# A change to a kernel

A Trainium2 kernel in raw Bass. Each change is traced through the code before it is run; then its result is given, and at the end why.

## The inputs

From the reference program:

~~~python
kernel_name = 'mk_gnn_preln_d2_gnn_r8_1e8d78'
~~~

The reference program's inputs, by name, type and shape:

~~~text
x: float32 [3750, 256]
src: int32 [120000]
dst: int32 [120000]
edge_type_8: int32 [120000]
L0_gnn_conv_weights: float32 [8, 4, 256, 64]
L0_gnn_attn_l: float32 [8, 4, 64]
L0_gnn_attn_r: float32 [8, 4, 64]
L0_gnn_h_bias: float32 [256]
L1_gnn_basis: float32 [4, 256, 256]
L1_gnn_comp: float32 [8, 4]
L1_gnn_loop_w: float32 [256, 256]
L1_gnn_h_bias: float32 [256]
L1_gnn_ln_gamma: float32 [256]
L1_gnn_ln_beta: float32 [256]
~~~

## The kernel

This version passes the check below. Parts that the changes do not touch are left out, as marked.

~~~python
from contextlib import ExitStack
import concourse.bass as bass
import numpy as np
from concourse import mybir
N, E, D, NREL, NH, HD = 3750, 120000, 256, 8, 4, 64
NB = 30
TAIL = N - (NB - 1) * 128
PAIRS = (E + NB * 255) // 256
CH = 2 * PAIRS
G = 32
KT = -(-CH // 128)
PAD = KT * 128 - CH
GROUPS = [(PAD, G - PAD)] + [(k, G) for k in range(G, KT * 128, G)]
SLOTS = E // 128 + NB
TWOS = (SLOTS - NB) // 2 * 2
END1 = G + TWOS
# ... lines 17 to 22 stand in the diff
PARTS = (slice(0, 112), slice(112, ER))
EP = E + 128
ROW0 = D + NH
WIDE = NREL * (ROW0 + NH)
CW = 424
FAR = 1048576.0
NEG = -1e30
CUT = 1e31
BIG = float(2.0**100)
F32, I32, BF16, FR = mybir.dt.float32, mybir.dt.int32, mybir.dt.bfloat16, mybir.dt.float32r
UPPER = -4096
ND = 5
CUTS = 15
SIGNS = 21
TURN = 25
EASED = 15
ALU = mybir.AluOpType
ACT = mybir.ActivationFunctionType
AX = mybir.AxisListType.X
VE, SE, SYE = mybir.EngineType.DVE, mybir.EngineType.Activation, mybir.EngineType.SP
def program(nc, x, src, dst, et, w0, al, ar, hb0, basis, comp, loopw, hb1, gam, bet, out):
    tab0 = nc.dram_tensor("tab0", [NB * 128 * NREL, ROW0], F32).ap()
    tab1 = nc.dram_tensor("tab1", [NB * 128 * NREL, D], F32).ap()
    w1d = nc.dram_tensor("w1d", [128, 2, 2048], F32).ap()
    xn = nc.dram_tensor("xn", [NB, 128, D], F32).ap()
    tab1p = tab1.rearrange("(q r) f -> q (r f)", r=NREL)
    sdst = nc.dram_tensor("sdst", [EP, 1], F32).ap()
    skey = nc.dram_tensor("skey", [EP, 1], F32).ap()
    okey = nc.dram_tensor("okey", [E], F32).ap()
    place = nc.dram_tensor("place", [N, 1], F32).ap()
    dlt = nc.dram_tensor("dlt", [KT * 128, 128], BF16).ap()
    typ = nc.dram_tensor("typ", [KT * 128, 128], BF16).ap()
    qd = nc.dram_tensor("qd", [KT * 128, 127], F32).ap()
    maskd = nc.dram_tensor("maskd", [6, KT, 4, 4, G], F32).ap()
    rtot = nc.dram_tensor("rtot", [ER], F32).ap()
    ctx = ExitStack()
    with ctx:
        def sb(name, shape, dt=F32):
            return ctx.enter_context(nc.sbuf_tensor(name, shape, dt))
        def sem(name):
            return ctx.enter_context(nc.semaphore(name))
        def over(name, shape, dt, at):
# ... lines 65 to 68 left out
        ACC = sb("ACC", [128, NB * ROW0])
        z_at = nc.sbuf_base
        Z = sb("Z", [128, 2 * G * ROW0])
# ... lines 72 to 79 left out
        OHZ = sb("OHZ", [128, 2 * G * 128])
        OH = OHZ.rearrange("p (s k d) -> p s k d", s=2, d=128)
        ERB = ACC[:, 6656:6656 + NB * 32]
        DLB = OHZ[:, G * 128:].bitcast(BF16).rearrange("p (s k e) -> p s k e", s=2, e=128)
# ... lines 84 to 98 left out
        IDX = sb("IDX", [128, 130])
        before, ident, after = IDX[:, 0:128], IDX[:, 1:129], IDX[:, 2:130]
# ... lines 101 to 120 left out
        MT = ACC[:, 5632:7680]
# ... lines 122 to 156 left out
        ERG = sb("ERG", [128, G // 2, 96], BF16)
# ... lines 158 to 170 left out
        EV = sb("EV", [128, G * 4])
        E2 = sb("E2", [128, G * 4])
# ... lines 173 to 201 left out
        PB = [ctx.enter_context(nc.psum_tensor(f"PB{i}", [128, 512], F32)) for i in range(8)]
# ... lines 203 to 205 left out
        def sort_if_needed(e):
# ... lines 207 to 212 left out
            def chain(s, base):
                done = [0]
                def link(ins):
                    ins.then_inc(s, 1)
                    done[0] += 1
                    hold(s, base + done[0])
                return link, done
# ... lines 220 to 225 left out
            def piece(i, second):
                link, done = chain(q_c[second], i * (28 if second else 26))
                e.dma_start(di, dst[bass.ds(i * ER, ER)].rearrange("(p o) -> p o", o=1)).then_inc(q_l[second], 16)
                e.dma_start(dr, dst[bass.ds(i * ER, ER)].rearrange("(o q) -> o q", o=1).to_broadcast([ER, ER]))\
                    .then_inc(q_l[second], 16)
                if second:
                    e.dma_start(key, okey[bass.ds(i * ER, ER)].rearrange("(p o) -> p o", o=1)).then_inc(q_l[second], 16)
                hold(q_l[second], (i + 1) * (48 if second else 32))
                e.indirect_dma_start(cnt, None, place, bass.IndirectOffsetOnAxis(ap=di, axis=0)).then_inc(q_g[second], 16)
# ... lines 235 to 247 left out
                e.indirect_dma_start(place, bass.IndirectOffsetOnAxis(ap=qn[:, 0:1], axis=0), new, None,
                                     bounds_check=N - 1, oob_is_err=False).then_inc(q_s[second], 16)
                if second:
                    link(e.tensor_tensor(pos, cnt, rank, ALU.add))
                    link(e.tensor_copy(qn[:, 1:2], pos))
                    at = bass.IndirectOffsetOnAxis(ap=qn[:, 1:2], axis=0)
# ... lines 254 to 257 left out
                assert done[0] == (28 if second else 26), done
            with e.If(e.value_load(flag[0:1, 0:1], min_val=0, max_val=E) > 0):
                link, done = chain(q_a, 0)
# ... lines 261 to 302 left out
        s_sr, s_pair, s_add, s_acc, s_o1, s_ge, s_pl = (
            sem(f"s_{n}") for n in ("sr", "pair", "add", "acc", "o1", "ge", "pl"))
# ... lines 305 to 330 left out
        NG = len(GROUPS)
# ... lines 332 to 334 left out
        NPAIR = CH // 2
        NUNIT = len(UNITS)
# ... lines 337 to 350 left out
        def pair_no(g, q):
            return (GROUPS[g][0] - PAD) // 2 + q
        def units_before(k):
            return sum(a < k for a, n in UNITS)
        def units_of(g):
            k0, n = GROUPS1[g]
            return range(units_before(k0), units_before(k0 + n))
# ... lines 358 to 363 left out
        def scored(g, half):
            return sum(halves(i) for i in range(g)) + half + 1
        def all_scored(g):
            return scored(g, halves(g) - 1)
        def mask_loads(g):
            return 1 if GROUPS[g][1] == G else 4
# ... lines 370 to 377 left out
        def landed(layer, g, k):
            if layer == 0:
                return d_fe[g % 2][0], sum(16 * GROUPS[i][1] for i in range(g % 2, g + 1, 2))
            before = sum(16 * GROUPS[i][1] for i in range(g % 2, NG, 2)) if k == 0 else 0
            return d_fe[g % 2][k], before + sum(16 * (part(i, c) == k) for i in range(g % 2, g + 1, 2) for c in range(GROUPS1[i][1])
                                               if not absent(GROUPS1[i][0] + c))
        def part(g, c):
            return c // 4 if g == len(GROUPS1) - 1 else c // 8
        def absent(k):
            return k < UNITS[0][0]
        def rows0(g):
            return FE[:, g % 2, 0:GROUPS[g][1], :]
        def rows1(g, k):
            return FE[:, g % 2, k, 0:D]
        def added_by(g):
            return NPAIR + units_before(GROUPS1[g][0] + GROUPS1[g][1])
        def finished_in(g):
            return g - 4
        def product_of(r, j):
            return 5 * NB + (5 * r if r < finished_in(NG - 1) else 4 * r + finished_in(NG - 1)) + j + 1
        def own_product(r):
            return product_of(r, 4) if r < finished_in(NG - 1) else product_of(NB, 0) + r - finished_in(NG - 1)
        def moved(r, j):
            return 3 * NB + 4 * r + j + 1
        LATE = finished_in(NG - 1)
        def flip_bank(r):
            return PB[4 if r >= LATE else 1]
        def quarter_bank(r, j):
            return PB[2 + j % 2 if r >= LATE else (0, 6, 7, 1)[j]]
        def own_bank(r):
            return PB[2 + r - LATE if r >= LATE else 0]
        def flipped(r):
            return HTL[max(r - LATE, 0)]
        def block_rows(e, engine, r, t):
            if r == NB - 1:
                return t[full:full + min(128, t.shape[0] - full)]
            at = nc.values_load_multi_w_load_instructions(
                nbi[0:1, r:r + 1], engines=[engine], min_val=0, max_val=(NB - 2) * 128, skip_runtime_bounds_check_because=
                "the table of ranks holds the numbers of blocks 0 to NB - 2, times 128")[1]
            return t[bass.ds(at[0], 128)]
        class Order:
            def __init__(self, own):
                self.own, self.count, self.past = own, {}, []
            def of(self, s=None):
                s = s or self.own
                self.count[s.num] = n = self.count.get(s.num, 0) + 1
                self.past = [(s, n), *self.past[:1]]
                return s, 1
            def last(self, k=1):
                return self.past[k - 1]
        def head_rows(n):
            return (lambda t: t.rearrange("p (h k) -> p h k", h=4),
# ... lines 430 to 438 stand in the diff
            return t.rearrange("p (r f) -> p r f", f=D)
        def heads(t):
            return t[:, :, 0:NREL * ROW0].rearrange("p c (r f) -> p c r f", f=ROW0)[:, :, :, D:ROW0]
        def stores(b):
            return 16 * (b // 2)
        def by_chunk(t):
            return t.rearrange("(t p) -> p t", p=128)
        ctx.enter_context(nc.allow_non_contiguous_dma(reason="columns of at most 125 words"))
        block = ctx.enter_context(nc.Block())
        @block.sync
        def _(sp):
            def load_x(i):
                a, b = XS[i]
                sp.dma_start(X[:, a:b, :], x[a * 128:b * 128, :].rearrange("(b p) f -> p b f", p=128)).then_inc(d_x[i], 16)
            load_x(0)
            for j in range(4):
                n = slice(512 * j, 512 * j + 512)
                sp.dma_start(W0[:, :, n], w0.rearrange("(c p) n -> p c n", p=128)[:, :, n]).then_inc(d_w[j], 16)
            load_x(1)
            for a, t in enumerate((al, ar)):
                sp.dma_start(ALR[a], t.rearrange("(o r) h d -> o (r h d)", o=1).to_broadcast([128, 2048])).then_inc(d_a[a], 16)
            def load_behind(b):
                if b == 0:
                    load_x(2)
                if b == 1:
                    for p in PARTS:
                        sp.dma_start(DN.bitcast(I32)[p, :], dst.rearrange("(p c) -> p c", c=EC)[p, :]).then_inc(d_e[0], 16)
                        sp.dma_start(SN.bitcast(I32)[p, :], src.rearrange("(p c) -> p c", c=EC)[p, :]).then_inc(d_e[1], 16)
                if b == 2:
                    for p in PARTS:
                        sp.dma_start(TN.bitcast(I32)[p, :], et.rearrange("(p c) -> p c", c=EC)[p, :]).then_inc(d_e[3], 16)
                if b in (4, 8):
                    load_x(3 + b // 8)
                if b == 9:
                    sp.dma_start(X[0:TAIL, NB - 1, :], x[full:N, :]).then_inc(d_x[5], 16)
                if b in (16, 28):
                    c = b // 28
                    sp.wait_ge(s_w1p, c + 1)
                    sp.dma_start(w1d[:, c, :], (PRD, W0[:, 0, :])[c]).then_inc(d_w1, 16)
            to = tab0.rearrange("(b p r) f -> b p r f", p=128, r=NREL)
            for b in range(NB):
                if b == ND - 1:
# ... lines 481 to 500 left out
                width = D if b < ND else ROW0
                sp.dma_start(to[b][:, :, 0:width], ST[:, b % 2, :, 0:width]).then_inc(d_tab[b % 2], 16)
# ... lines 503 to 524 left out
            def load_targets(g):
                k0, n = GROUPS[g]
                sp.dma_start(DLB[:, g % 2, 0:n, :].rearrange("p k e -> p (k e)"),
                             dlt[k0:k0 + n, :].rearrange("(o k) e -> o (k e)", o=1).to_broadcast([128, n * 128])
                             ).then_inc(d_dlb[g % 2], 16)
            def load_types(g):
                k0, n = GROUPS[g]
                a = -(-n // 8)
                sp.dma_start(TY[0:32 * a, g % 2, 0:128 * n // a],
                             typ[k0:k0 + n, :].rearrange("(a k) e -> a (k e)", a=a).unsqueeze(1).to_broadcast([a, 32, 128 * n // a])
                             ).then_inc(d_ty[g % 2], 16)
            def load_masks(g):
                k0, n = GROUPS[g]
                w = 4 // mask_loads(g)
                for h in range(0, 4, w):
                    sp.dma_start(MK[:, :, n * h:n * h + n * w],
                                 maskd[:, k0 // 128, k0 % 128 // G, h:h + w, k0 % G:k0 % G + n].rearrange("(o i) h k -> o i (h k)", o=1)).then_inc(d_gm, 16)
            def load_steps(g):
                k0, n = GROUPS[g]
                sp.dma_start(QQ[0:4 * n, 1:128],
                             qd[k0:k0 + n, :].unsqueeze(0).to_broadcast([4, n, 127])).then_inc(d_gq, 16)
# ... lines 546 to 623 left out
        def _(pool):
# ... lines 625 to 655 left out
                pool.wait_ge(d_a[c], 16)
            for i in range(8):
                a, c, u = i // 4, i // 2 % 2, i % 2
                n = slice(1024 * u, 1024 * u + 1024)
                if i > 1:
                    pool.wait_ge(s_fr, i - 1)
                pool.tensor_tensor(PRD[:, n], W0[:, c, n], ALR[a][:, n], ALU.mult).then_inc(*o.of(s_fm))
            pool.wait_ge(d_b, 32)
            pool.wait_ge(d_m, 16)
            pool.wait_ge(s_wh, 8)
            pool.wait_ge(s_fr, 8)
            def relation_weights(c, relations):
                for r in relations:
                    w = (PRD, W0[:, 0, :])[c][:, 256 * r:256 * r + 256]
                    pool.tensor_scalar(w, BAS[:, c, 0, :], cmp_[:, 4 * r:4 * r + 1], None, ALU.mult).then_inc(*o.of())
                    for b in range(1, 4):
                        pool.wait_ge(*o.last())
                        pool.tensor_scalar(MT[:, 512:768], BAS[:, c, b, :], cmp_[:, 4 * r + b:4 * r + b + 1],
                                           None, ALU.mult).then_inc(*o.of())
                        pool.wait_ge(*o.last())
                        pool.tensor_tensor(w, w, MT[:, 512:768], ALU.add).then_inc(
                            *o.of(s_w1p if r == NREL - 1 and b == 3 else None))
            relation_weights(0, range(NREL))
            relation_weights(1, range(3))
            pool.wait_ge(s_flag, 1)
            pool.wait_ge(d_key, 8 * 16)
            sort_if_needed(pool)
            relation_weights(1, range(3, 5))
            pool.wait_ge(s_off, 1)
            for t in range(KT):
                at = bass.IndirectOffsetOnAxis(ap=offi[:, t:t + 1], axis=0)
                pool.indirect_dma_start(TD[:, t, :], None, sdst, at).then_inc(d_off, 16)
                pool.indirect_dma_start(TK[:, t, :], None, skey, at).then_inc(d_off, 16)
            relation_weights(1, range(5, NREL))
            def fetch(layer, g, tab, width):
                k0, n = (GROUPS, GROUPS1)[layer][g]
                for k in range(n):
                    if layer == 0 and g >= 2:
                        if k % 4 == 0:
                            pool.wait_ge(s_pair, min(pair_no(g - 2, k // 2 + 2), pair_no(g - 1, 0)))
                        if k == 4:
                            pool.wait_ge(s_es, g)
# ... lines 698 to 704 stand in the diff
                    to = FE[:, g % 2, k, 0:width] if layer else rows0(g)[:, k, :]
                    pool.indirect_dma_start(to, None, tab, at).then_inc(d_fe[g % 2][part(g, k) * layer], 16)
            pool.wait_ge(s_mm, 5 * NB)
            pool.wait_ge(s_ev, 3 * NB)
            pool.wait_ge(s_kt, VISITS)
            pool.wait_ge(d_el, 16 * ND)
            pool.wait_ge(d_w1, 32)
            for i in range(2):
                pool.wait_ge(d_tab[i], 16 * (NB // 2 + 2 * i))
            for g in range(NG):
                fetch(0, g, tab0, ROW0)
            pool.wait_ge(s_es, NG)
            for t in range(KT):
                at = bass.IndirectOffsetOnAxis(ap=offi1[:, t:t + 1], axis=0)
                pool.indirect_dma_start(TD[:, t, :], None, sdst, at).then_inc(d_off, 16)
                pool.indirect_dma_start(ERM[:, 128 * t:128 * t + 128], None, skey, at).then_inc(d_off, 16)
            pool.wait_ge(d_off, 16 * 4 * KT)
            pool.tensor_tensor(TD[:, :, :], TD[:, :, :], lo1[:, :].unsqueeze(2).to_broadcast([128, KT, 128]),
                               ALU.subtract).then_inc(*o.of(s_loc))
            for j in range(4):
                pool.wait_ge(d_st[j], 16 * NB)
            pool.wait_ge(s_ki, 2)
            for g in range(len(GROUPS1)):
                fetch(1, g, tab1, D)
        @block.vector
        def _(dv):
            o = Order(o_dve)
            dv.memset(X[:, NB - 1, :], 0.0).then_inc(*o.of(s_zero))
            dv.memset(nxi[:, :], 1 << 20).then_inc(*o.of(s_zero))
            dv.wait_ge(s_const, 1)
            dv.tensor_copy(idb[:, :], ident[:, :]).then_inc(*o.of())
            dv.tensor_copy(pid[:, 0:1], kid[:, 0:1]).then_inc(*o.of())
            dv.wait_ge(*o.last())
            dv.tensor_scalar(pid[:, 1:2], pid[:, 0:1], 28, 2, ALU.bitwise_and, ALU.logical_shift_right).then_inc(*o.of())
            dv.wait_ge(*o.last())
            dv.tensor_scalar(pid[:, 0:1], pid[:, 0:1], 99, None, ALU.bitwise_and).then_inc(*o.of())
            dv.wait_ge(*o.last())
            dv.tensor_copy(own[:, :], pid[:, :]).then_inc(*o.of())
            dv.wait_ge(*o.last())
            dv.tensor_scalar(pick[:, :], key16[:, :], own[:, 0:1], None, ALU.is_equal).then_inc(*o.of(s_pick))
            def norm_scale(a, b, no):
                dv.wait_ge(*o.last())
# ... lines 747 to 800 left out
            def units_first():
# ... lines 802 to 818 left out
                on(dv.tensor_scalar(end61[:, twos], inc[:, :], float(G), None, ALU.add))
                on(dv.tensor_tensor(nbf[:, :], inc[:, :], bse[:, :], ALU.subtract))
                on(dv.tensor_scalar(bse[:, :], bse[:, :], float(G), None, ALU.add))
# ... lines 822 to 828 left out
                for i, end in ((0, UNITS[0][0]), (NB + 1, G), (ENT - 1, FAR)):
# ... lines 830 to 870 left out
                on(dv.tensor_scalar(unit_at[:, 64:64 + G], PB[5][0:KT, 384:384 + G], float(ROW0), None, ALU.mult))
# ... lines 872 to 921 left out
            def edge_counts():
# ... lines 923 to 930 left out
                dv.tensor_scalar(i, i, G - 1, None, ALU.bitwise_and).then_inc(*o.of())
# ... lines 932 to 936 left out
                dv.tensor_scalar(MC[:, 1, :], MA[:, 1, :], G - 1.0, None, ALU.is_lt).then_inc(*o.of())
# ... lines 938 to 1031 left out
            def masks():
# ... lines 1033 to 1067 left out
                dv.tensor_copy(MR, PB[5][0:48, 384:512].rearrange("p (g k) -> p g k", g=4).unsqueeze(2)
                               .to_broadcast([48, 4, 4, G])).then_inc(*o.of(s_mr))
# ... lines 1070 to 1113 left out
                    last_columns(b)
                elif b == ND - 1:
                    for k in range(ND):
                        last_columns(k)
                if b == 3:
                    first_norm(3)
                elif b > 3 and b + 5 < NB:
                    first_stats(b + 5)
                if b > 3 and b % 3 == 0 and b + 3 < NB:
                    norm_scale(b + 3, b + 6, 4 + (b - 3) // 3)
                if b >= ND - 1:
                    next(counts, None)
            for _ in counts:
                pass
            masks()
            dv.wait_ge(s_tl, NB)
            for i in range(3):
                dv.wait_ge(*o.last())
                dv.tensor_copy(ER3[:, i, :], ERB).then_inc(*o.of(s_er if i == 2 else None))
                if i < 2:
                    dv.wait_ge(*o.last())
                    dv.tensor_tensor(ERB, ERB, ER3[:, i, :], ALU.subtract).then_inc(*o.of())
            dv.wait_ge(s_mm, 5 * NB)
            dv.wait_ge(s_hi, NB)
            dv.wait_ge(s_w1p, 2)
            dv.wait_ge(*o.last())
            dv.memset(ACC[:, :], 0.0).then_inc(*o.of(s_acc))
            places = {}
            def load_places(g):
                k0, n = GROUPS[g]
                at = nc.values_load_multi_w_load_instructions(
                    b260[k0 // 128:k0 // 128 + 1, k0 % 128 // 2:(k0 % 128 + n) // 2], engines=[VE],
                    min_val=0, max_val=(NB - 1) * ROW0, skip_runtime_bounds_check_because=
                    "the number of the block is clamped to NB - 1 on the chip")[1]
                for i, v in enumerate(at):
                    places[pair_no(g, i)] = v
            def load_units(units):
                k0, n = UNITS[units[0]]
                a = k0 % 128 // 2 if n == 2 else 64 + k0
                at = nc.values_load_multi_w_load_instructions(
                    unit_at[k0 // 128:k0 // 128 + 1, a:a + len(units)], engines=[VE],
                    min_val=0, max_val=(NB - 1) * ROW0, skip_runtime_bounds_check_because=
# ... lines 1156 to 1166 stand in the diff
                dv.wait_ge(d_ty[g % 2], 16 * (g // 2 + 1))
                for i in range(0, 128 * min(n, 8), 512):
                    dv.wait_ge(s_sc, scored(g, i // 512))
                    dv.scalar_tensor_tensor(ERM[0:rows_, i:i + min(512, 2 * w - i)], TY[0:rows_, g % 2, i:i + min(512, 2 * w - i)], own[0:rows_, 1:2],
                                            PB[2 + i // 512][0:rows_, 0:min(512, 2 * w - i)], ALU.is_equal, ALU.mult).then_inc(*o.of(s_ty))
            def onehot0(g, c):
                k0, n = GROUPS[g]
                w = min(8, n - c)
                if g and g < NG - 1:
                    dv.wait_ge(s_pair, min(pair_no(g - 1, c // 2 + 4), pair_no(g, 0)))
                dv.tensor_tensor(OH[:, slot0(g), c:c + w, :], DL[:, k0 + c:k0 + c + w].unsqueeze(2).to_broadcast([128, w, 128]),
                                 (iob[:, :] if c and g == NG - 1 else lanes).unsqueeze(1).to_broadcast([128, w, 128]), ALU.is_equal).then_inc(*o.of(s_oh))
            def scale_rows(g, c):
                s, n = g % 2, GROUPS[g][1]
                w = min(8, n - c)
                f = rows0(g)[:, c:c + w, 0:D].rearrange("p k (h d) -> p k h d", h=4)
                weights = PB[5][:, 256:256 + 4 * n].rearrange("p (h k) -> p k h", h=4)[:, c:c + w, :]
                dv.wait_ge(*o.last(2))
                dv.tensor_tensor(f, f, weights.unsqueeze(3).to_broadcast([128, w, 4, HD]),
                                 ALU.mult).then_inc(*o.of(s_sr))
            def attend(g):
                k0, n = GROUPS[g]
                R, s = 4 * n, g % 2
                hk, first, final = head_rows(n)
                et_, etr = PB[4][0:R, 0:128], PB[4][0:R, 127::-1]
                qf, qb = QQ[0:R, 0:128], QQ[0:R, 128:0:-1]
                ga, gb, mf, mb, co, gr = (MK[:, i, 0:R] for i in range(6))
                dv.wait_ge(*landed(0, g, 0))
                dv.wait_ge(s_es, g + 1)
                dv.tensor_tensor(EV[:, 0:R].rearrange("p (h k) -> p k h", h=4), rows0(g)[:, :, D:ROW0],
                                 PB[4][:, 128:128 + R].rearrange("p (k h) -> p k h", h=4), ALU.add).then_inc(*o.of())
                dv.wait_ge(*o.last())
                dv.scalar_tensor_tensor(E2[:, 0:R], EV[:, 0:R], 0.2, EV[:, 0:R], ALU.mult, ALU.max).then_inc(*o.of(s_e2))
                dv.wait_ge(d_gm, 16 * sum(mask_loads(i) for i in range(g + 1)))
                dv.tensor_tensor(cgv, first(mf), sp4[:, :], ALU.add).then_inc(*o.of())
                dv.wait_ge(*o.last(2))
                dv.tensor_tensor(g0, first(gr), sp4[:, :], ALU.add).then_inc(*o.of())
                dv.wait_ge(*o.last(2))
                dv.memset(final(CF[:, 1, 0:R]), -CUT).then_inc(*o.of())
                yield
                dv.wait_ge(d_gq, 16 * (g + 1))
                dv.wait_ge(s_et, g + 1)
# ... lines 1209 to 1267 left out
            def rescale(g):
                at = places[pair_no(g, 0)]
                a = ACC[:, bass.ds(at, D)].rearrange("p (h d) -> p h d", h=4)
                den = ACC[:, bass.ds(dv.snap(at + D, min_val=D, max_val=(NB - 1) * ROW0 + D), 4)]
# ... lines 1272 to 1275 left out
            def finish(r):
                s = r % 2
                no = FIN + r
                a = ACC[:, ROW0 * r:ROW0 * r + D].rearrange("p (h d) -> p h d", h=4)
                sums = H0[:, 0, :]
                dv.wait_ge(*o.last())
                dv.tensor_scalar(dn4[:, s, :], ACC[:, ROW0 * r + D:ROW0 * (r + 1)], 1e-30, None, ALU.max).then_inc(*o.of())
                dv.wait_ge(*o.last())
                dv.reciprocal(rc4[:, s, :], dn4[:, s, :]).then_inc(*o.of())
                dv.wait_ge(*o.last())
                dv.tensor_tensor(sums.rearrange("p (h d) -> p h d", h=4), a,
                                 rc4[:, s, :].unsqueeze(2).to_broadcast([128, 4, HD]), ALU.mult).then_inc(*o.of())
                if r == 0:
                    dv.wait_ge(d_hb, 16)
                dv.wait_ge(*o.last())
                dv.tensor_tensor(sums, sums, HB0[:, :], ALU.add).then_inc(*o.of())
                dv.wait_ge(d_xb[s], 16 * (r // 2 + 1))
                dv.wait_ge(*o.last())
                dv.tensor_tensor(XB[:, s, :], XB[:, s, :], sums, ALU.add).then_inc(*o.of(s_xn))
                dv.wait_ge(*o.last())
                dv.bn_stats(st6[:, r, :], XB[:, s, :]).then_inc(*o.of())
                dv.wait_ge(*o.last())
                dv.bn_aggr(mv[:, r, :], st6[:, r, :]).then_inc(*o.of())
                dv.wait_ge(*o.last())
                dv.tensor_scalar(ve[:, r:r + 1], mv[:, r:r + 1, 1], 1e-5, None, ALU.add).then_inc(*o.of(s_ve))
                yield
                dv.wait_ge(s_sd, no)
                dv.reciprocal(rs[:, r:r + 1], sd[:, r:r + 1]).then_inc(*o.of())
                dv.wait_ge(*o.last())
                dv.scalar_tensor_tensor(nmr[:, r:r + 1], mv[:, r:r + 1, 0], -1.0, rs[:, r:r + 1], ALU.mult,
                                        ALU.mult).then_inc(*o.of(s_nm))
            lanes, shift, gamma = PB[5][:, 384:512], PB[0][:, 0:256], PB[5][:, 0:256]
            dv.wait_ge(*o.last())
            dv.tensor_copy(lanes, iob[:, :]).then_inc(*o.of())
            dv.wait_ge(*o.last())
            types(0)
            load_places(0)
            onehot0(0, 0)
            for g in range(NG):
                k0, n = GROUPS[g]
                q0 = pair_no(g, 0)
                begun, before = (added_ahead(g - 1), GROUPS[g - 1][1] // 2) if g else (0, 0)
                steps = attend(g)
                next(steps)
                next(steps)
                if g == NG - 1:
# ... lines 1322 to 1338 stand in the diff
                if g + 1 < NG:
                    next(norm, None)
                for c in range(8, n, 8):
                    scale_rows(g, c)
                    if c == 8 and g + 1 < NG:
# ... lines 1344 to 1352 stand in the diff
                    for c in range(8, n, 8):
                        onehot0(g, c)
                    onehot0(g + 1, 0)
                    load_places(g + 1)
                if g == NG - 2:
# ... lines 1358 to 1367 stand in the diff
                for _ in finish(r):
                    pass
            for i in range(2):
                dv.wait_ge(s_pt, VISITS + i + 1)
                dv.tensor_copy(KI[:, 512 * i:512 * i + 512], PB[6 + i][:, :]).then_inc(*o.of(s_ki))
# ... lines 1373 to 1379 stand in the diff
            dv.wait_ge(*o.last())
            dv.wait_ge(s_kt, VISITS + 2)
            dv.tensor_copy(lanes, iob[:, :]).then_inc(*o.of())
            dv.tensor_copy(shift, rows[:, 3, :]).then_inc(*o.of())
            dv.tensor_copy(gamma, rows[:, 2, :]).then_inc(*o.of())
            dv.wait_ge(*o.last())
            onehot(0)
            onehot(1)
            def stats(a, b):
                for r in range(a, b):
                    dv.wait_ge(s_ge, r + 1)
                    dv.wait_ge(*o.last())
                    dv.bn_stats(st6[:, r, :], ACC[:, ROW0 * r:ROW0 * r + D]).then_inc(*o.of())
                    dv.wait_ge(*o.last())
                    dv.bn_aggr(mv[:, r, :], st6[:, r, :]).then_inc(*o.of())
                dv.wait_ge(*o.last())
                dv.tensor_scalar(ve[:, a:b], mv[:, a:b, 1], 1e-5, None, ALU.add).then_inc(*o.of(s_ve))
            def scaled(a, b, no):
                dv.wait_ge(s_sd, no)
                dv.wait_ge(*o.last())
                dv.reciprocal(rs[:, a:b], sd[:, a:b]).then_inc(*o.of())
                for r in range(a, b):
                    t = ACC[:, ROW0 * r:ROW0 * r + D]
                    dv.wait_ge(*o.last())
                    dv.scalar_tensor_tensor(t, t, mv[:, r, 0:1], gamma, ALU.subtract, ALU.mult).then_inc(*o.of())
                    dv.wait_ge(*o.last())
                    dv.scalar_tensor_tensor(X[:, r, :], t, rs[:, r:r + 1], X[:, r, :], ALU.mult, ALU.add).then_inc(*o.of(s_pl))
            dv.wait_ge(s_own, NB)
            for g in range(len(GROUPS1)):
                units = units_of(g)
# ... lines 1410 to 1416 stand in the diff
                    dv.tensor_tensor(X[:, g, :], X[:, g, :], shift, ALU.add).then_inc(*o.of())
                if g + 2 < len(GROUPS1):
                    onehot(g + 2)
                for i, (a, b, ready, at, then) in enumerate(ENDS):
                    if g == then:
                        scaled(a, b, FIN + NB + i)
                    if g == at:
                        stats(a, b)
            for i, (a, b, ready, at, then) in enumerate(ENDS):
                if at is None:
                    stats(a, b)
                if then is None:
                    scaled(a, b, FIN + NB + i)
        @block.scalar
        def _(ac):
            o = Order(o_act)
            def root(a, b, no):
                ac.wait_ge(s_ve, no)
                ac.activation(sd[:, a:b], ve[:, a:b], ACT.Sqrt).then_inc(*o.of(s_sd))
            def relu(b):
                ac.wait_ge(s_nm, norm_of(b))
                if b > 1:
                    ac.wait_ge(s_tr, b - 1)
                ac.activation(H[:, b % 2, :], X[:, b, :], ACT.Relu, bias=nmr[:, b:b + 1],
                              scale=rs[:, b:b + 1]).then_inc(*o.of(s_h))
            def upper(b):
                ac.wait_ge(s_hm, b + 1)
                if reuses_hx(b):
                    ac.wait_ge(s_mm, product_no(b - 2, 4))
                ac.activation(hx_of(b, 0), H0[:, b % 2, :], ACT.Copy).then_inc(*o.of(s_hi))
            def columns(b, j):
                s = b % 2
                ac.wait_ge(s_mm, product_no(b, j))
                if b > 1:
                    ac.wait_ge(d_tab[s], stores(b))
                if b >= ND:
                    ac.activation(STF[:, s, CW * j:CW * j + CW], PB[j][:, 0:CW], ACT.Copy).then_inc(*o.of(s_ev))
                else:
                    ac.activation(ST[:, s, 2 * j:2 * j + 2, 0:D], PB[j][:, :].rearrange("p (r f) -> p r f", r=2),
                                  ACT.Copy).then_inc(*o.of(s_ev))
            root(0, 2, 1)
            for b in range(2):
# ... lines 1459 to 1515 left out
            def stage(g):
                k0, n = GROUPS[g]
                at = nc.values_load_multi_w_load_instructions(
                    b32[k0 // 128:k0 // 128 + 1, k0 % 128 // 2:(k0 % 128 + n) // 2], engines=[SE],
# ... lines 1520 to 1523 left out
                for q in range(n // 2):
                    ac.activation(ERG[:, q, :].rearrange("p (i r) -> p i r", i=3), ER3[:, :, bass.ds(at[q], 32)],
# ... lines 1526 to 1531 left out
            def move_own(r):
                ac.wait_ge(s_mm, own_product(r))
                ac.activation(ACC[:, ROW0 * r:ROW0 * r + D], own_bank(r)[:, 0:D], ACT.Copy).then_inc(*o.of(s_own))
# ... lines 1535 to 1553 left out
            for g in range(NG):
                k0, n = GROUPS[g]
# ... lines 1556 to 1582 left out
            ac.wait_ge(s_oh, batch_no(NG - 1, G))
# ... lines 1584 to 1589 left out
            for i, (first, end, ready, at, then) in enumerate(ENDS):
                ac.wait_ge(s_add, added_by(ready))
                for r in range(first, end):
                    t = ACC[:, ROW0 * r:ROW0 * r + D]
# ... lines 1594 to 1596 left out
        def _(pe):
# ... lines 1598 to 1600 left out
                    pe.wait_ge(s_lo, b - 1)
                to = PB[6 + b % 2]
                pe.transpose(to[:, 0:128], H[:, b % 2, 0:128], ident[:, :])
                pe.transpose(to[:, 128:256], H[:, b % 2, 128:256], ident[:, :]).then_inc(s_tr, 1)
            def product(upper, lower, to, parts):
                for i, hx in enumerate((upper, lower)):
                    for c in range(2):
                        for u in range(2 - i):
                            last = pe.matmul(to, hx[:, 128 * c:128 * c + 128], parts[u](c),
                                             start=(i == 0 and c == 0 and u == 0), stop=(i == 1 and c == 1))
                last.then_inc(s_mm, 1)
            def columns(b, j):
                if b == 0:
                    pe.wait_ge(s_wh, 2 * j + 2)
                    pe.wait_ge(s_wx, 2 * j + 2)
                if b == ND and j == 0:
                    pe.wait_ge(s_wh, 11)
                    pe.wait_ge(s_wx, 11)
                if j == 0:
                    pe.wait_ge(s_hi, b + 1)
                    pe.wait_ge(s_lo, b + 1)
                if b and j == 0:
                    pe.wait_ge(s_e0, b)
                elif j == 4:
                    pe.wait_ge(s_tl, b)
                elif b:
                    pe.wait_ge(s_ev, 3 * (b - 1) + j)
                if b < ND:
                    n, parts = 512, [lambda c, w=w: features(w[:, c, :], j) for w in (WH, WX)]
                else:
                    n = min(CW, WIDE - CW * j)
                    parts = [lambda c, w=w: w[:, c, CW * j:CW * j + n] for w in (WH, WX)]
                product(hx_of(b, 0), hx_of(b, 1), PB[j][:, 0:n], parts)
            def rest(b):
                if b == 0:
                    pe.wait_ge(s_wh, 9)
                    pe.wait_ge(s_wx, 9)
                else:
                    pe.wait_ge(s_tl, b - 1)
                product(hx_of(b, 0), hx_of(b, 1), PB[4 + b % 2][:, 0:64], [lambda c, w=w: w[:, c, :] for w in (weh, wex)])
            pair = 0
            def weigh(g, k, n, width, slot):
# ... lines 1643 to 1656 stand in the diff
            for b in range(NB):
                columns(b, 0)
                columns(b, 1)
                if 0 < b < NB - 1:
                    flip(b + 1)
                if b == CUTS + 6:
                    pe.wait_ge(s_bkc, 1)
                    pe.transpose(PB[5][0:KT, 256:384], bkc[:, :], ident[:, :])
                    pe.transpose(PB[5][0:KT, 384:512], blc[:, :], ident[:, :]).then_inc(s_bt, 1)
                columns(b, 2)
                columns(b, 3)
                if b >= ND:
                    columns(b, 4)
                elif b == ND - 1:
                    for k in range(ND):
                        rest(k)
                if b == CUTS:
                    pe.wait_ge(s_cn, 1)
                    pe.wait_ge(s_sg, 1)
                    pe.matmul(PB[5][:, 256:288], ones[0:ER, :], cnp[0:ER, 0:32], start=True, stop=True).then_inc(s_cs, 1)
                if 0 <= b - TURN < VISITS:
                    v = b - TURN
                    pe.wait_ge(s_loc, 1)
                    pe.wait_ge(d_off, 16 * 2 * KT)
                    if v:
                        pe.wait_ge(s_kt, v)
                    else:
                        pe.wait_ge(s_blk, 1)
                    for i in range(2):
                        pe.transpose(PB[5][:, 128 * i:128 * i + 128], TL[:, 2 * v + i, :], ident[:, :])
                    for i in range(2):
                        last = pe.transpose(PB[5][:, 256 + 128 * i:384 + 128 * i], TK[:, 2 * v + i, :], ident[:, :])
                    last.then_inc(s_pt, 1)
                if b == NB - 1:
                    pe.wait_ge(s_bkc, 2)
                    pe.wait_ge(s_kt, VISITS)
                    pe.transpose(PB[5][0:KT, 384:512], bkc[:, :], ident[:, :]).then_inc(s_bt, 1)
            def scores(g, half):
                k0, n = GROUPS[g]
                if half == 0:
                    pe.wait_ge(s_eg, g + 1)
                    if g == 0:
                        pe.wait_ge(s_ev, 3 * NB)
                        pe.wait_ge(s_tl, NB)
                for m in (2 * half, 2 * half + 1):
                    for a in range(-(-n // 8)):
# ... lines 1703 to 1705 left out
                        for i in range(3):
                            last = pe.matmul(PB[2 + half][32 * a:32 * a + 32, 256 * (m % 2):256 * (m % 2) + 256],
# ... lines 1708 to 1732 left out
            def flip_block(r):
                pe.wait_ge(s_h, NB + r + 1)
                if r < LATE:
                    pe.wait_ge(s_add, pair_no(r + 4, 1))
# ... lines 1737 to 1739 left out
            def block_products(r):
# ... lines 1741 to 1743 left out
                for j in range(4):
                    if r < LATE and j < 3:
                        pe.wait_ge(s_add, pair_no(r + 4, j + 2))
# ... lines 1747 to 1774 left out
            pe.matmul(PB[5][:, 256:256 + KT], before, dl, start=True, stop=False)
# ... lines 1776 to 1783 left out
            for half in range(halves(0)):
                scores(0, half)
            select(0)
            pe.wait_ge(s_acc, 1)
            for g in range(NG):
                k0, n = GROUPS[g]
# ... lines 1790 to 1830 left out
            pe.wait_ge(s_add, NPAIR)
# ... lines 1832 to 1839 left out
            for g in range(len(GROUPS1)):
                pe.wait_ge(s_o1, g + 1)
                for u in units_of(g):
                    k, n = UNITS[u]
                    if u == units_of(g)[0] or part(g, k % G) != part(g, k % G - 1):
                        pe.wait_ge(*landed(1, g, part(g, k % G)))
                    weigh(g, k % G, n, D, g % 2)
# ... lines 1847 to 1864 left out
~~~

## The check

Each version is built for the chip and then run in the instruction-level simulator with its race detector on. The run must end, and the outputs must be finite and agree with the reference within bounds. A version can fail by a data race, a semaphore race, a deadlock, NaN or inf, wrong values, a read of memory that it has not written, or a refusal by the build. The simulator fills memory that was never written with NaN and refuses most reads of bytes that still belong to an earlier tile. The race detector takes semaphore waits and drains, with what follows from them, as order. Queue order serves between TensorE's matmuls and transposes, except in the row-tile case below; on another engine it does not order a compute instruction's write after an earlier compute instruction's read, whatever the distance. It also counts as data races, when nothing orders them, two engines on one PSUM bank and 32-partition quadrant, reads included; two matmuls from different row tiles of one tiling mode into one bank and quadrant; and two Pool instructions in which different Q7 cores both read or both write the same 16 partitions, the cores being counted from each operand's start partition. A wait on an engine's compute instruction covers its earlier compute instructions. Most reads of SBUF or PSUM bytes last written under another tensor's name are refused, padding included.

## Change 1, to the kernel above

~~~diff
--- before.py
+++ after.py
@@ -17,6 +17,8 @@
 GROUPS1 = [(k, min(G, END1 - k)) for k in range(0, END1, G)]
 UNITS = [(k, 1) for k in range(G - (SLOTS - TWOS), G)] + [(k, 2) for k in range(G, END1, 2)]
 ENT = 2 * NB + 3
+PLACES = 12
+TOLD = 4
 ENDS = [(3 * i, 3 * i + 3, 3 * i + 4, 3 * i + 5, 3 * i + 6) for i in range(8)] + [
     (24, 26, 27, 28, 29), (26, 27, 29, 29, None), (27, NB, 30, None, None)]
 ER, EC = 125, 960
@@ -430,9 +432,14 @@
                     lambda t: t.rearrange("p (h k) -> p h k", h=4)[:, :, 0],
                     lambda t: t.rearrange("p (h k) -> p h k", h=4)[:, :, n - 1])
         cgv, g0, m0, fz, fe, fm = (g4[:, i, :] for i in range(6))
-        rings = (6, 7, 1, 0), (6, 7, 1, 2, 3)
+        rings = (6, 7, 1, 0), (6, 7, 1, 2, 3, 4)
         def bank(p):
-            return PB[rings[0][p % 4] if p < NPAIR else rings[1][(p - NPAIR) % 5]]
+            return PB[rings[0][p % 4]]
+        def place1(u):
+            half = D * (u % 2)
+            return PB[rings[1][u % PLACES // 2]][:, half:half + D]
+        def told(n):
+            return NPAIR + -(-n // TOLD)
         def features(t, j):
             return t[:, 2 * ROW0 * j:2 * ROW0 * (j + 1)].rearrange("p (r f) -> p r f", f=ROW0)[:, :, 0:D]
         def two(t):
@@ -698,7 +705,7 @@
                         elif k == 24:
                             pool.wait_ge(s_sc, scored(g, 0))
                     if layer and k % 8 == 0 and g >= 2:
-                        pool.wait_ge(s_pair, NPAIR + units_before(k0 - 2 * G + k + (16 if g == len(GROUPS1) - 1 else 8)))
+                        pool.wait_ge(s_pair, told(units_before(k0 - 2 * G + k + (16 if g == len(GROUPS1) - 1 else 8))))
                     if layer and absent(k0 + k):
                         continue
                     at = bass.IndirectOffsetOnAxis(ap=KI[:, k0 + k:k0 + k + 1], axis=0)
@@ -1156,11 +1163,17 @@
                     "the number of the block comes from a table of 0 to NB - 1 on the chip")[1]
                 for u, v in zip(units, at):
                     places[u] = v
-            def add(i, width, done):
+            def add(i, width):
                 a = ACC[:, bass.ds(places[i], width)]
                 previous = o.last()
-                dv.wait_ge(s_pair, done + i + 1)
-                dv.tensor_tensor(a, a, bank(done + i)[:, 0:width], ALU.add).wait_op(*previous, "sem-ge").then_inc(*o.of(s_add))
+                dv.wait_ge(s_pair, i + 1)
+                dv.tensor_tensor(a, a, bank(i)[:, 0:width], ALU.add).wait_op(*previous, "sem-ge").then_inc(*o.of(s_add))
+            def add1(u):
+                a = ACC[:, bass.ds(places[u], D)]
+                previous = o.last()
+                if u % TOLD == 0:
+                    dv.wait_ge(s_pair, told(u + 1))
+                dv.tensor_tensor(a, a, place1(u), ALU.add).wait_op(*previous, "sem-ge").then_inc(*o.of(s_add))
             def types(g):
                 n = GROUPS[g][1]
                 rows_, w = 32 * -(-n // 8), 64 * min(n, 8)
@@ -1322,17 +1335,17 @@
                     onehot0(g, 24)
                 cut = cuts(g)
                 for q in range(begun, min(cut[0], before)):
-                    add(q0 - before + q, ROW0, 0)
+                    add(q0 - before + q, ROW0)
                 next(steps)
                 for q in range(cut[0], min(cut[1], before)):
-                    add(q0 - before + q, ROW0, 0)
+                    add(q0 - before + q, ROW0)
                 next(steps)
                 for q in range(cut[1], min(cut[2], before)):
-                    add(q0 - before + q, ROW0, 0)
+                    add(q0 - before + q, ROW0)
                 next(steps, None)
                 scale_rows(g, 0)
                 for q in range(cut[2], before):
-                    add(q0 - before + q, ROW0, 0)
+                    add(q0 - before + q, ROW0)
                 if g:
                     rescale(g)
                 norm = finish(finished_in(g)) if finished_in(g) >= 0 else iter(())
@@ -1344,9 +1357,9 @@
                         next(norm, None)
                     if c == 8 or g == NG - 1:
                         for q in range(3 * (c // 8 - 1), 3 * (c // 8)):
-                            add(q0 + q, ROW0, 0)
+                            add(q0 + q, ROW0)
                     elif c == 16:
-                        add(q0 + 3, ROW0, 0)
+                        add(q0 + 3, ROW0)
                 if g + 1 < NG:
                     types(g + 1)
                 if g + 1 < NG:
@@ -1358,10 +1371,10 @@
                     for q in range(added_in_turn(g), added_ahead(g)):
                         if q in (7, 9):
                             onehot0(NG - 1, 8 * (q // 2 - 2))
-                        add(q0 + q, ROW0, 0)
+                        add(q0 + q, ROW0)
             next(norm, None)
             for q in range(added_in_turn(NG - 1), GROUPS[NG - 1][1] // 2):
-                add(pair_no(NG - 1, q), ROW0, 0)
+                add(pair_no(NG - 1, q), ROW0)
                 if q == added_in_turn(NG - 1):
                     next(norm, None)
             for r in range(LATE + 1, NB):
@@ -1373,7 +1386,7 @@
             def onehot(g):
                 k0, n = GROUPS1[g]
                 if g >= 2:
-                    dv.wait_ge(s_pair, NPAIR + units_before(k0 - G))
+                    dv.wait_ge(s_pair, told(units_before(k0 - G)))
                 dv.tensor_tensor(OH[:, g % 2, 0:n, :], DL[:, k0:k0 + n].unsqueeze(2).to_broadcast([128, n, 128]),
                                  lanes.unsqueeze(1).to_broadcast([128, n, 128]), ALU.is_equal).then_inc(*o.of(s_o1))
             dv.wait_ge(d_rows, 2 * 16)
@@ -1410,7 +1423,7 @@
                 for i in range(0, len(units), 16):
                     load_units(units[i:i + 16])
                     for u in units[i:i + 16]:
-                        add(u, D, NPAIR)
+                        add1(u)
                 if g < NB:
                     if g == 0:
                         dv.wait_ge(d_back, 6 * 16)
@@ -1643,14 +1656,15 @@
                 nonlocal pair
                 if 4 <= pair < NPAIR:
                     pe.wait_ge(s_add, pair - 3)
-                if pair >= NPAIR + 5:
-                    pe.wait_ge(s_add, pair - 4)
-                p = bank(pair)[:, 0:width]
+                if pair >= NPAIR + PLACES and (pair - NPAIR) % 2 == 0:
+                    pe.wait_ge(s_add, pair - PLACES + 2)
+                p = bank(pair)[:, 0:width] if pair < NPAIR else place1(pair - NPAIR)
                 for i in range(n):
                     rows_ = rows1(g, k + i) if width == D else rows0(g)[:, k + i, :]
                     last = pe.matmul(p, OH[:, slot, k + i, :], rows_, start=(i == 0), stop=(i == n - 1))
-                last.then_inc(s_pair, 1)
                 pair += 1
+                if pair <= NPAIR or (pair - NPAIR) % TOLD == 0 or pair == NPAIR + NUNIT:
+                    last.then_inc(s_pair, 1)
             pe.wait_ge(s_const, 1)
             flip(0)
             flip(1)
~~~

### Trace

**Step 1. The hunks.**
- Constants: `PLACES = 12`, `TOLD = 4`.
- `rings[1]` gains bank 4. `bank` serves layer 0 only. `place1(u)` is half `u % 2` (256 columns) of `PB[rings[1][u % 12 // 2]]`. `told(n) = NPAIR + ceil(n/4)`.
- Pool `fetch`: the layer-1 wait on `s_pair` goes through `told`.
- `add` loses `done`. The new `add1` waits on `s_pair` when `u % 4 == 0` and reads `place1(u)`.
- Four hunks drop the `0` argument of the layer-0 `add` calls.
- `onehot`: its wait goes through `told`.
- The layer-1 loop calls `add1`.
- `weigh`: waits on `s_add` on even units from 12 on, and increments `s_pair` per layer-0 pair, every fourth unit and at the last unit.

**Step 2. Numbers.** PAIRS = 127650 // 256 = 498, CH = 996, NPAIR = 498, KT = 8, PAD = 28, NG = 32. SLOTS = 967, TWOS = 936, END1 = 968. GROUPS1 has 31 groups, the last `(960, 8)`. UNITS has 31 singles (k = 1..31) and 468 doubles, so NUNIT = 499. Group 0 holds units 0..30. Group g in 1..29 holds units U(g) = 31 + 16(g−1) to U(g)+15. Group 30 holds 495..498. Every U(g) with g ≥ 1 is 3 mod 4.

**Step 3. Counts on `s_pair`.** `pair += 1` now precedes the test. Layer 0 increments for pair 1..498, as before, and `bank(i)` is unchanged there. Layer 1 increments after units 3, 7, …, 495 (124 increments) and after unit 498, ending at 498 + 125 = 623. The largest wait, `told(497)` at u = 496, is 498 + 125 = 623, which is reached. The Trainium skill, "PSUM — Partial Sum Buffer", states that matmuls start and complete in program order, so one increment covers the three units before it.

**Step 4. Do TensorE and VectorE meet in one bank?**
- Units 0,1 use PB6; 2,3 PB7; 4,5 PB1; 6,7 PB2; 8,9 PB3; 10,11 PB4; 12,13 PB6 again.
- `add1(0)` waits for `told(1)` = 499, so units 0..3 are complete and both halves of PB6 and PB7 are written. `add1(1..3)` follow that wait on the same queue. A block of four units always covers two whole banks.
- Reuse: at u = 12, `pe.wait_ge(s_add, pair - PLACES + 2)` is 498 + 2, which needs adds 0 and 1 done. At u = 498 it needs adds through unit 487, the previous users of that bank (498 % 12 = 6, PB2, units 486 and 487). Odd units follow the even unit's wait.
- `start=True` on the odd half clears the bank's written-bits but not its data, and the even unit's group has already ended. Each output is 256 fp32 columns inside one bank, and `add1` takes one PSUM input.

The ring is ordered in both directions.

**Step 5. Is PB4 free at unit 10?** TensorE's first layer-1 matmul follows `pe.wait_ge(s_o1, g + 1)`. That increment comes from `onehot(0)`, which VectorE issues after all `attend` reads of PB4, and a wait on an instruction covers its earlier ones. `flip_bank(r)` is PB4 for r ≥ LATE = 27. The ScalarE reads of those flips lie in lines left out, so this stays undecided. It would show at unit 10 if nothing orders them.

**Step 6. Does the coarser count close a cycle at `onehot`?** The VectorE order is: adds of group g, then `onehot(g + 2)`, then adds of group g+1.
- `onehot(2)`: k0 = 64, `units_before(32)` = 31, `told(31)` = 498 + 8, which needs units 0..31. Unit 31 opens group 1. TensorE needs `s_o1 ≥ 2`, and `onehot(1)` was issued before the loop. It also needs `s_add` ≥ 498 + 20 at u = 30, and that is met.
- `add1(28)` waits for `told(29)`, also through unit 31.
- Middle trip: `onehot(g+2)` needs unit U(g+1), which needs only `onehot(g+1)` and the landing of group g+1.
- Last trip, `onehot(30)`: `units_before(928)` = 479, so it needs unit 479, the first unit of group 29.

VectorE itself closes no cycle here, provided the first rows of the next group land.

**Step 7. Does Pool wait on rows it has yet to fetch?** `fetch(1, g)` waits at k = 0, 8, 16, 24 for `told(units_before(k0 - 64 + k + 8))`.
- g = 2, k0 = 64: the arguments are 8, 16, 24, 32. `units_before` gives 7, 15, 23, 31, rounded up to 8, 16, 24, 32. The last needs unit 31 of group 1, whose fetch was issued earlier with no wait.
- g = 3, k0 = 96: the arguments are 40, 48, 56, 64, giving 35, 39, 43, 47, rounded to 36, 40, 44, 48. At k = 24 Pool needs unit 47, the first of group 2, slot 0. TensorE needs `landed(1, 2, 0)`, issued in `fetch(1, 2)`, and `s_o1 ≥ 3`. `onehot(2)` follows the adds of group 0 and unit 31, so it does not depend on group 3.
- At k = 24 the general need is unit U(g−1), whose group was fetched earlier. Its one-hot follows the adds of group g−3. `add1` of the last block of group g−3 needs U(g−2), which is also earlier.
- g = 30, k0 = 960, n = 8, only k = 0: `units_before(912)` = 31 + 440 = 471, rounded to 472, which is unit 471 in group 28.

Rounding up only strengthens the protection of `FE`, and each wait points at older groups.

**Step 8. TensorE against VectorE across a group edge.** Is there a loop through `s_add`?
- `add1(44)` needs units 44..47. Unit 47 needs `onehot(2)`, issued before the adds of group 1. TensorE at u = 46 needs adds through 35, which are done.
- In general `add1(4m)` needs unit 4m+3, and the wait at u = 4m+2 needs adds through 4m−9.
- The last edge: `add1(492)` needs unit 495 of group 30. That needs `onehot(30)`, issued after the adds of group 28, and `fetch(1, 30)`, which follows `fetch(1, 29)`. The last wait of `fetch(1, 29)` needs U(28) = 463. All of these are older.
- `dv.wait_ge(d_back, …)` and the `scaled`/`stats` waits sit between the groups. `s_ge` follows `s_add` at `added_by(ready)` with ready < at, so those adds are already issued.

No cycle forms.

**Step 9. Semaphore values and the OH slot.** Only TensorE increments `s_pair`, and only VectorE increments `s_add`, one per add as before. `added_by` is therefore still exact. `onehot(g)` overwrites slot g % 2 after at least all units of group g−2. `add1` keeps `wait_op(*previous)`, which orders successive updates of `ACC`. The values summed are those of the old ring.

**Step 10. Weighing.** The printed lines show no certain fault. The counts match (step 3), the ring is ordered (step 4), and the waits form no cycle (steps 6 to 8). The riskiest new access is TensorE's write into PB4 at unit 10. Against VectorE it is closed by `pe.wait_ge(s_o1, g + 1)`, and on reuse by `pe.wait_ge(s_add, pair - PLACES + 2)`. Against ScalarE the ordering is in unseen lines, which leaves a possible race. The forecast is a pass.

Verdict before the run: it passes the check (chance of passing: 80 in 100).

### Result

The version passed the check. It also gave the right result on a Trainium2 chip.

## Why change 1 passed

A near version failed with a data race:

~~~text
PsumBankConflict: PSUM bank conflict (core 0): PE WRITE(PB6) and the earlier DVE READ(PB6) both use PSUM bank 6, partitions 0-31, and nothing orders them: the earlier instruction is DVE instruction #2464 and engine PE is only synchronized with DVE instructions through #2463.
Prior Instruction I-17513 : DVE TensorTensor wait:S[s_add]>=499 out=[dt.float32@ACC_set:R[DVE_tmp_17516][[7800, 128], [1, 256]]] in=[dt.float32@ACC_set:R[DVE_tmp_17516][[7800, 128], [1, 256]], dt.float32@PB6_set+256:[[512, 128], [1, 256]]] op=AluOpType.add  update:S[s_add]++1
[cut]
~~~

From that version to this one:

~~~diff
--- before.py
+++ after.py
@@ -1657,6 +1657,6 @@
                 if 4 <= pair < NPAIR:
                     pe.wait_ge(s_add, pair - 3)
-                if pair >= NPAIR + PLACES:
-                    pe.wait_ge(s_add, pair - PLACES + 1)
+                if pair >= NPAIR + PLACES and (pair - NPAIR) % 2 == 0:
+                    pe.wait_ge(s_add, pair - PLACES + 2)
                 p = bank(pair)[:, 0:width] if pair < NPAIR else place1(pair - NPAIR)
                 for i in range(n):
~~~

The weak point was reuse of the layer-1 ring. `place1` puts two units in one bank, so units 0 and 1 share PB6, and unit 12 returns to it. The rule is stated in the Trainium skill, "PSUM — Partial Sum Buffer": two engines collide on one bank and quadrant even at different columns, so the guard has to cover the bank. The message applies the same rule.

The near version waited `pe.wait_ge(s_add, pair - PLACES + 1)`. At unit 12 that is 498 + 12 − 11 = 499, the add of unit 0 alone. The instruction in the message, I-17513, reads `PB6_set+256` behind `S[s_add]>=499`: the add of unit 1, which raises the count to 500. TensorE was synchronized through #2463, one short of #2464. The PE write is likely unit 12, into columns 0 to 255.

This version waits `pair - PLACES + 2` on even units, which is 500 at unit 12, so both halves have been read. The odd unit follows that wait on the same queue. In the other direction, `told(u + 1)` releases four units at once, two whole banks (at u = 496 the last three units), so VectorE does not read a bank whose second half is still being written. The near version on a chip: not run.

The trace in hindsight. Step 4 decided it: 498 + 2 at unit 12 is the wait that the near version lacked.

Step 1, "Four hunks drop the `0` argument", is false: three do. Step 8, "with ready < at", is false for `(26, 27, 29, 29, None)`, where both are 29; `stats` follows the adds of group 29, so no cycle forms.

Step 5 rested on left-out ScalarE reads of PB4; the pass shows no race there. Step 10 ranked PB4 as riskiest, while the near run failed on the reuse of PB6.

To carry over. When a change packs two matmul results into halves of one PSUM bank, check that the wait before the bank is rewritten counts the reads of both halves, and that the reader's wait covers both writes.
